# A change to a kernel

A Trainium2 kernel in raw Bass for eight cores. Each change is traced through the code before it is run; then its result is given, and at the end why.

## The inputs

From the reference program:

~~~python
kernel_name = 'mk_early_fusion_d1_tok_img256_7d6ab7'
~~~

The reference program's inputs, by name, type and shape, before any split over the cores:

~~~text
x: float32 [4, 256, 64, 64]
txt: float32 [4, 512, 256]
L0_tok_bases: float32 [256, 3]
L0_tok_W_spline: float32 [256, 768]
L0_tok_b_spline: float32 [256]
L0_tok_W_base: float32 [256, 256]
L0_tok_b_base: float32 [256]
L0_attn_t: float32 [4]
L0_attn_w_qkv: float32 [256, 384]
L0_attn_mem_kv: float32 [2, 4, 32, 4]
L0_attn_w_out: float32 [128, 256]
L0_attn_b_out: float32 [256]
L0_attn_g_out: float32 [256]
L0_attn_g_pre: float32 [256]
L0_ffn_W_ih: float32 [1024, 256]
L0_ffn_W_hh: float32 [1024, 256]
L0_ffn_b_ih: float32 [1024]
L0_ffn_b_hh: float32 [1024]
L0_ffn_W_lin: float32 [2, 256]
L0_ffn_b_lin: float32 [2]
L0_ffn_fw_att: float32 [1, 256]
L0_ffn_bw_att: float32 [1, 256]
~~~

## The kernel

This version passes the check below. Parts that the changes do not touch are left out, as marked.

~~~python
import concourse.bass as bass
from concourse import mybir
from contextlib import ExitStack
F32 = mybir.dt.float32
F16 = mybir.dt.float16
I32 = mybir.dt.int32
ALU = mybir.AluOpType
ACT = mybir.ActivationFunctionType
AX = mybir.AxisListType
CORES = 8
P = 128
E = 256
HALVES = E // P
HEADS, DH, MEM = 4, 32, 4
NB = 3
CH = 256
TPC = CH // P
LN_EPS = 1e-5
NORM_MIN = 1e-12
ROOT_E = float(E) ** 0.5
W_SCALE = 2.0 ** 9
H_SCALE = 2.0 ** 10
GATE_SCALE = W_SCALE * H_SCALE
SEGMENTS = 72
WARM = 56
GROUP = 3
COLS_X = SEGMENTS + 2
JOINT_TOL = 2.0 ** -17
GATES = (2, 0, 1, 3)
def reach(engine, semaphore, value):
    if value > 0:
        engine.wait_ge(semaphore, value)
G2 = 2
COLS = SEGMENTS * GROUP
X_PARTS = ((1, 0), (0, 0), (0, 1))
X_BLOCKS = [(half, pair, g) for half in range(HALVES) for pair in range(2) for g in range(G2)]
X_WORK = [(*b, kc, wp, xp) for b in X_BLOCKS for kc in range(HALVES) for wp, xp in X_PARTS]
def gate_view(bank):
    return bank[:, 0:G2 * COLS].rearrange("p (g t k) -> p g t k", g=G2, t=GROUP)
def x_product(pe, bank, wih, xr, work, l0, k0, segs, first):
    half, pair, g, kc, wp, xp = work
    return pe.matmul(gate_view(bank)[:, g, :, segs], wih[:, wp, kc, half * 4 + pair * 2 + g, :],
                     xr[:, xp, kc, l0:l0 + GROUP, k0 + segs.start:k0 + segs.stop],
                     start=(first and g == 0 and kc == 0 and (wp, xp) == X_PARTS[0]), stop=False, skip_group_check=True)
def token_phase(nc, keep, args):
    (x, txt, bases, w_spline, b_spline, w_base, b_base, w_qkv, mem_k, mem_v, w_out, b_out, g_out, g_pre,
     w_ih, w_hh, b_ih, b_hh) = args
    rows, xr_words, xr, hid, ident, ones = [keep[k] for k in ("rows", "xr_words", "xr", "hid", "ident", "ones")]
    wih, whh = keep["wih"], keep["whh"]
    T = x.shape[1] + txt.shape[0]
    CI, CT = x.shape[1] // CH, txt.shape[0] // CH
    C = CI + CT
    ORDER = [*range(CI, C), *range(CI)]
    WIDE = 4
    WC = WIDE * P
    N = T // WC
    AHEAD = 3
    assert N * WC == T
    EARLY = N - 2
    BLOCKS = [N - 1, *range(N - 1)]
    FIRST = EARLY * WC // CH
    COPIES = "ssvsvsvvv"
    assert CT * CH == WC and len(COPIES) == N
    with ExitStack() as ctx:
        def sb(name, shape, dt=F32):
            return ctx.enter_context(nc.sbuf_tensor(name, shape, dt))
        def sem(name):
            return ctx.enter_context(nc.semaphore(name))
        wsp = sb("wsp", [P, 2, NB, HALVES, E], F16)
        wba = sb("wba", [P, HALVES, E])
        wqkv = sb("wqkv", [P, 2, HALVES, 3 * P], F16)
# ... lines 72 to 89 left out
        ones16 = sb("ones16", [P, P], F16)
# ... lines 91 to 108 left out
        unT = sb("unT", [P, 2, HALVES * CH], F16)
# ... lines 110 to 123 left out
        wminus = [sb(f"wminus{i}", [P, WIDE]) for i in range(2)]
        wshift = [sb(f"wshift{i}", [P, WIDE]) for i in range(2)]
        wvar = sb("wvar", [P, WIDE])
        wrstd = [sb(f"wrstd{i}", [P, WIDE]) for i in range(2)]
        bank = keep["bank"]
        p_tok = bank[0:2]
        p_uT, p_k, p_q, p_v, p_qT, p_c = bank[2:8]
        p_eT = bank[0:2]
        p_mem = bank[2]
        p_y, p_yg = bank[0:2], bank[2:4]
        p_wT = [[bank[4], bank[5]], [bank[6], bank[7]]]
        squares = sb("squares", [P, WIDE, E])
        wun_both = sb("wun_both", [P, 2, WIDE, E])
# ... lines 137 to 143 left out
        v_all = xr_words[:, 0:T].rearrange("p (t d) -> p t d", d=P)
# ... lines 145 to 180 left out
        scale_ready = sem("scale_ready")
        un_ready = sem("un_ready")
        s_ready = sem("s_ready")
        uT_psum = sem("uT_psum")
        uT_ready = sem("uT_ready")
        k_psum = sem("k_psum")
        q_psum = sem("q_psum")
        v_psum = sem("v_psum")
        k_kept = sem("k_kept")
        v_kept = sem("v_kept")
        kstep = sem("kstep")
        qstep = sem("qstep")
        qs_ready = sem("qs_ready")
        q_exp = sem("q_exp")
        qn_ready = sem("qn_ready")
# ... lines 196 to 237 left out
        PARTS = ((1, 0), (0, 0), (0, 1))
        SPLINES = (NB - 1, *range(NB - 1))
        POOL_NB = NB - 1
        STEPS = 5
        SPLIT = 2 * HALVES * STEPS
        def chunk(c, width=CH):
            return slice(c * width, (c + 1) * width)
        def tiles(c, per=TPC):
            return slice(c * per, (c + 1) * per)
        LSEG = T // SEGMENTS
        KSEG = WC // LSEG
        assert KSEG * LSEG == WC
        def xr_cols(part, h, j):
            return xr[:, part, h, 0:LSEG, 1 + j * KSEG:1 + (j + 1) * KSEG]
        def by_segment(p_w):
            return p_w[:].rearrange("p (k l) -> p l k", l=LSEG)
        def slot(c):
            return 1 if c == C - 1 else 0
        def slots(c):
            return slice(slot(c) * TPC, (slot(c) + 1) * TPC)
        def copied(n):
            return (eT_act if COPIES[n] == "s" else eT_dve), COPIES[:n + 1].count(COPIES[n])
        def load_text(eng, c):
            eng.dma_start(rows[:, tiles(c), :], txt[chunk(c - CI), :].rearrange("(t p) d -> p t d", p=P))\
                .then_inc(txt_in[c - CI], 16)
        block = ctx.enter_context(nc.Block())
        @block.sync
        def _(sp):
            def load_x(k):
                reach(sp, silu_ready, k - 1)
                reach(sp, spline_ready, (k - 1) * NB)
                sp.dma_start(xc[k % 2][:], x[:, chunk(k)].rearrange("(h p) n -> p h n", p=P)).then_inc(x_in[k % 2], 16)
            sp.dma_start(hbase[:], bases).then_inc(hbase_in, 16)
            load_x(0)
            for j in SPLINES:
                sp.dma_start(wsp32[:, j], w_spline[:, j]).then_inc(wsp_in[j], 16)
            sp.dma_start(gpre[:], g_pre).then_inc(wqkv_in, 16)
            load_text(sp, CI)
            sp.dma_start(wba[:], w_base).then_inc(wba_in, 16)
            sp.dma_start(wqkv32, w_qkv).then_inc(wqkv_in, 16)
            for dst, src in ((bias_rows[0:1, 0, :], b_spline), (bias_rows[0:1, 1, :], b_base)):
                sp.dma_start(dst, src).then_inc(bias_rows_in, 16)
            load_x(1)
            load_text(sp, CI + 1)
            load_x(2)
            sp.dma_start(staged[:, 1], w_ih).then_inc(lstm_in, 16)
            sp.dma_start(wlast, w_ih[P - 1:P, HALVES - 1].rearrange("o m c -> o (m c)").broadcast_to([P, 8 * P]))\
                .then_inc(lstm_in, 16)
            sp.dma_start(hh_bias[:], b_hh).then_inc(lstm_in, 16)
            sp.wait_ge(wqkv_ready, HALVES)
            sp.dma_start(gate_bias, b_ih).then_inc(lstm_in, 16)
            load_x(3)
            sp.dma_start(staged[:, 0], w_hh).then_inc(whh_in, 16)
            for dst, src in ((wo, w_out), (mk, mem_k), (mv, mem_v), (bo, b_out.broadcast_to([P, E])),
                             (go, g_out.broadcast_to([P, E]))):
                sp.dma_start(dst[:], src).then_inc(weights_in, 16)
            for k in range(4, CI):
                load_x(k)
                if k == 7:
                    sp.wait_ge(bias_sum, 1)
                    sp.wait_ge(last_out, HALVES)
                    sp.dma_start(staged[P - 1:P, 1, HALVES - 1].rearrange("o m c -> o (m c)"), gate_bias)\
                        .then_inc(bias_in, 16)
        @block.gpsimd
        def _(pool):
# ... lines 303 to 307 left out
            pool.memset(w_row[:], W_SCALE).then_inc(consts, 1)
            pool.memset(ones16[:], 1.0).then_inc(consts, 1)
            pool.wait_ge(consts, 7)
            pool.affine_select(out=ident[:], in_=ident[:], compare_op=ALU.not_equal, fill=1.0, base=0,
# ... lines 312 to 316 left out
            def last_feature_out(k):
                pool.wait_ge(lstm_in, 4 * 16)
                w = staged[:, 1, k].rearrange("p m c -> p (m c)")
                pool.tensor_tensor(w, w, wlast, ALU.subtract).then_inc(last_out, 1)
# ... lines 321 to 338 left out
            def splines_low(k):
                reach(pool, tok_psum, k - 1)
                for n, j in enumerate(SPLINES):
                    if n > 0:
                        pool.wait_ge(spline_ready, k * NB + n + 1)
                        pool.tensor_tensor(spl_parts[k % 2][:, 1, j], spl[:, j], spl_parts[k % 2][:, 0, j], ALU.subtract)\
                            .then_inc(low_pool, 1)
# ... lines 346 to 348 left out
            def norm_powers(c):
                pool.wait_ge(roots_in, 2 * c + 2)
                pool.tensor_tensor(proot[slot(c)][:], vroot[slot(c)][:], expo[:], ALU.pow).then_inc(roots, 1)
            def residual_rows(c):
                pool.wait_ge(un_ready, c + 1)
                pool.wait_ge(scale_ready, 2 * c + 2)
                for t in range(TPC):
                    row = rows[:, ORDER[c] * TPC + t, :]
                    pool.tensor_scalar(row, row, sone[c % 2][:, t:t + 1], smean[c % 2][:, t:t + 1], ALU.mult, ALU.add)\
                        .then_inc(s_ready, 1)
# ... lines 359 to 405 left out
                    reach(pool, h1_ready, k - 1)
                    pool.tensor_tensor(rn[k % 2][:], sumsq[k % 3][:], root_expo[:], ALU.pow).then_inc(rn_ready, 1)
        @block.scalar
        def _(act):
            def rows_high(c):
                act.wait_ge(uT_psum, c + 1)
                reach(act, v_psum, c)
                act.activation(unT[:, 0], p_uT[:], ACT.Copy).then_inc(uhi_ready, 1)
            def splines(k, c):
                act.wait_ge(x_in[k % 2], 16 * (k // 2 + 1))
                reach(act, tok_psum, k - 1)
                reach(act, silu_ready, k)
                act.activation(slu[k % 2][:], xc[k % 2][:], ACT.Tanh, scale=0.5).then_inc(tanh_ready, 1)
                for n, j in enumerate(SPLINES):
                    reach(act, *((spl_low, k) if n == 0 else (low_pool, k * POOL_NB)))
                    for h in range(HALVES):
                        for dst in (spl[:, j, h, :], spl_parts[k % 2][:, 0, j, h, :]):
                            ins = act.activation(dst, xc[k % 2][:, h, :], ACT.Tanh, scale=hbase[:, h, j:j + 1])
                    ins.then_inc(spline_ready, 1)
                    if n == 0 and c >= 0:
                        rows_high(c)
# ... lines 427 to 430 left out
            act.wait_ge(wba_in, 16)
            act.activation(wba[:], wba[:], ACT.Copy, scale=0.5 * W_SCALE).then_inc(wba_ready, 1)
            act.wait_ge(gpre_ready, 1)
            act.wait_ge(wqkv_in, 2 * 16)
            for h in range(HALVES):
                act.activation(wqkv[:, 0, h, :], wqkv32[:, h, :], ACT.Copy, scale=gpre[:, h:h + 1]).then_inc(wqkv_step, 1)
            def keys(c):
                act.wait_ge(k_psum, c + 1)
                act.activation(kT_all[:, chunk(ORDER[c])], p_k[:, 0:CH], ACT.Copy, scale=1.0 / W_SCALE).then_inc(k_kept, 1)
            def values(c):
                act.wait_ge(v_psum, c + 1)
                act.activation(v_all[:, tiles(ORDER[c]), :].rearrange("p t d -> p (t d)"), p_v[:, 0:CH], ACT.Copy,
                               scale=1.0 / W_SCALE).then_inc(v_kept, 1)
            def queries_exp(c):
                act.wait_ge(qs_ready, c + 1)
                act.activation(qt[c % 2][:], qt[c % 2][:], ACT.Exp, scale=1.0 / W_SCALE).then_inc(q_exp, 1)
            def keys_exp(n):
                late = int(n >= EARLY)
                act.activation(kT_all[:, chunk(BLOCKS[n], WC)], kT_all[:, chunk(BLOCKS[n], WC)], ACT.Exp,
                               bias=kneg[:, late:late + 1], accum_out=zparts[:, n:n + 1]).then_inc(ek_ready, 1)
            def keys_copied(n):
                act.wait_ge(e_psum, n + 1)
                act.activation(ekT[n % 2].rearrange("p t d -> p (t d)"), p_eT[n % 2][:], ACT.Copy).then_inc(eT_act, 1)
            def queries_kept(c):
                act.wait_ge(qT_psum, c + 1)
                act.activation(qT_all[:, chunk(ORDER[c])], p_qT[:, 0:CH], ACT.Copy).then_inc(qT_ready, 1)
            for i in range(1, C - 1):
                if i >= 3:
# ... lines 459 to 498 left out
            act.wait_ge(weights_in, 16 * 5)
            act.activation(bo[:], bo[:], ACT.Copy, scale=1.0 / HEADS).then_inc(out_scaled, 1)
            act.activation(go[:], go[:], ACT.Copy, scale=ROOT_E).then_inc(out_scaled, 1)
            act.wait_ge(cT_psum, 1)
            act.activation(cT[:], p_c[:, 0:P], ACT.Copy).then_inc(cT_ready, 1)
            def rows_kept(j):
                act.wait_ge(wT_psum, j + 1)
                for h in range(1 if j == N - 2 else HALVES):
                    act.activation(xr_cols(0, h, j), by_segment(p_wT[j % 2][h]), ACT.Copy, scale=H_SCALE)\
                        .then_inc(xhi_ready, 1)
# ... lines 509 to 534 left out
        def _(pe):
# ... lines 536 to 554 left out
            def first_tokens():
                def product(t, j, h, wp, sp):
                    pe.matmul(p_tok[0][:, chunk(t, E)], spl_parts[0][:, sp, j, h, chunk(t, P)], wsp[:, wp, j, h, :],
                              start=(t == 0 and h == 0 and j == SPLINES[0] and (wp, sp) == PARTS[0]), stop=False,
                              skip_group_check=True)
# ... lines 560 to 572 left out
                for r in range(2):
                    mm = pe.matmul(p_c[:, 0:E], w_row[:], bias_rows[0:1, r, :], start=False, stop=(r == 1))
                mm.then_inc(bias_psum, 1)
                for n, j in enumerate(SPLINES):
                    pe.wait_ge(*((spl_low, 1) if n == 0 else (low_pool, n)))
# ... lines 578 to 588 left out
            def turned_queries(c):
                pe.wait_ge(qn_ready, c + 1)
                reach(pe, qT_ready, c)
                for t in range(TPC):
                    mm = pe.transpose(p_qT[:, chunk(t, P)], qt[c % 2][:, t, :], ident[:])
                mm.then_inc(qT_psum, 1)
            def turned_rows(c):
                pe.wait_ge(un_ready, c + 1)
                for h in range(HALVES):
                    for t in range(TPC):
                        mm = pe.transpose(p_uT[:, h * CH + t * P:h * CH + (t + 1) * P],
                                          un[c % 2][:, t, h * P:(h + 1) * P], ident[:])
                mm.then_inc(uT_psum, 1)
            def keys_queries_values(c):
                pe.wait_ge(uT_ready, c + 1)
                if c == 0:
                    pe.wait_ge(wqkv_ready, HALVES)
                reach(pe, k_kept, c)
                for h in range(HALVES):
                    for wp, up in PARTS:
                        mm = pe.matmul(p_k[:, 0:CH], wqkv[:, wp, h, P:2 * P], unT[:, up, chunk(h)],
                                       start=(h == 0 and (wp, up) == PARTS[0]), stop=(h == 1 and (wp, up) == PARTS[2]))
                mm.then_inc(k_psum, 1)
                for part, dst, taken, done in ((0, p_q, qs_ready, q_psum), (2, p_v, v_kept, v_psum)):
                    reach(pe, taken, c)
                    for t in range(TPC):
                        for h in range(HALVES):
                            for wp, up in PARTS:
                                mm = pe.matmul(dst[:, chunk(t, P)], unT[:, up, h * CH + t * P:h * CH + (t + 1) * P],
                                               wqkv[:, wp, h, part * P:(part + 1) * P],
                                               start=(h == 0 and (wp, up) == PARTS[0]),
                                               stop=(h == 1 and (wp, up) == PARTS[2]))
                    mm.then_inc(done, 1)
            def turned_keys(n):
                pe.wait_ge(ek_ready, n + 1)
                if n < 2:
                    pe.wait_ge(h_taken, CI - 1 + n)
                for t in range(WIDE):
                    mm = pe.transpose(p_eT[n % 2][:, chunk(t, P)], kT_all[:, BLOCKS[n] * WC + t * P:BLOCKS[n] * WC + (t + 1) * P],
                                      ident[:])
                mm.then_inc(e_psum, 1)
            def context(n):
                pe.wait_ge(*copied(n))
                late = n >= EARLY
                if n == EARLY:
                    pe.wait_ge(k_kept, C)
                pe.wait_ge(v_kept, C if late else FIRST)
                for t in range(WIDE):
                    mm = pe.matmul((p_k if late else p_c)[:, 0:P], ekT[n % 2][:, t, :], v_all[:, BLOCKS[n] * WIDE + t, :],
                                   start=(n in (0, EARLY) and t == 0), stop=(n in (EARLY - 1, N - 1) and t == WIDE - 1))
                return mm
            def spare(n, into=p_v):
                for _ in range(n):
                    pe.matmul(into[:], ones16[:], wsp[:, 0, 0].rearrange("p h e -> p (h e)"), start=True, stop=True)
            for _ in range(16):
                pe.matmul(p_v[:], ones16[:], ones16[:].unsqueeze(1).broadcast_to([P, 4, P]), start=True, stop=True)
            for i in range(C - 1):
                k = i - 1
                if k == 0:
                    first_tokens().then_inc(tok_psum, 1)
                elif 0 < k < CI:
                    reach(pe, h_taken, k - 1)
# ... lines 651 to 689 left out
            pe.wait_ge(cn_ready, 1)
            pe.transpose(p_c[:, 0:P], cnorm[:], ident[:]).then_inc(cT_psum, 1)
            spare(1)
            pe.wait_ge(cT_ready, 1)
            pe.matmul(p_c[:, P:P + E], cT[:], wo[:], start=True, stop=True).then_inc(cw_psum, 1)
            spare(2)
            pe.wait_ge(cw_ready, 1)
            def out_rows(j, mat, dst, taken, done):
                reach(pe, taken, j)
                pe.wait_ge(qT_ready, C if j == N - 2 else C - 1)
                for t in range(WIDE):
                    mm = pe.matmul(dst[t // 2][:, chunk(t % 2, E)], qT_all[:, j * WC + t * P:j * WC + (t + 1) * P],
                                   mat[:], start=True, stop=True)
                    if t % 2 == 1:
                        mm.then_inc(done, 1)
            out_rows(0, cw, p_y, sq_ready, y_psum)
            turned_queries(C - 1)
            pe.wait_ge(cwg_ready, 1)
            out_rows(0, cwg, p_yg, h1_ready, yg_psum)
            def projected(segs, first):
                pe.wait_ge(xlo_ready, (segs.stop - 1) // KSEG)
                for work in X_WORK:
                    half, pair = work[:2]
                    x_product(pe, bank[half * 2 + pair], wih, xr, work, LSEG - WARM, 0, segs, first)
            for j in range(1 - AHEAD, N + 1):
# ... lines 715 to 718 left out
                if j >= 1:
                    c = j - 1
                    reach(pe, xlo_ready, c - 1)
                    for t in range(WIDE):
                        pe.wait_ge(*((wun_ready, c * (WIDE - 1) + t + 1) if t < WIDE - 1 else (wun_pool, c + 1)))
                        for h in range(HALVES):
                            mm = pe.transpose(p_wT[c % 2][h][:, chunk(t, P)], wun[c % 2][:, t, h * P:(h + 1) * P],
                                              ident[:])
                    mm.then_inc(wT_psum, 1)
                    if c == N - 3:
                        pe.wait_ge(sq_ready, N)
# ... lines 730 to 737 left out
        def _(dve):
            G = TPC * HEADS
            dve.wait_ge(hbase_in, 16)
            dve.tensor_scalar(hbase[:], hbase[:], 0.5, None, ALU.mult).then_inc(hbase_ready, 1)
            def spline_weights(n):
                j = SPLINES[n]
                dve.wait_ge(wsp_in[j], 16)
                dve.tensor_scalar(wsp[:, 0, j], wsp32[:, j], 0.5 * W_SCALE, None, ALU.mult).then_inc(wsp_step, 1)
                dve.wait_ge(wsp_step, n + 1)
                dve.scalar_tensor_tensor(wsp[:, 1, j], wsp32[:, j], 0.5 * W_SCALE, wsp[:, 0, j], ALU.mult, ALU.subtract)\
                    .then_inc(wsp_ready, 1)
            def image_parts(k):
                dve.wait_ge(tanh_ready, k + 1)
                dve.scalar_tensor_tensor(slu[k % 2][:], slu[k % 2][:], 1.0, xc[k % 2][:], ALU.add, ALU.mult)\
                    .then_inc(silu_ready, 1)
                j = SPLINES[0]
                dve.wait_ge(spline_ready, k * NB + 1)
                dve.tensor_tensor(spl_parts[k % 2][:, 1, j], spl[:, j], spl_parts[k % 2][:, 0, j], ALU.subtract)\
                    .then_inc(spl_low, 1)
# ... lines 757 to 762 left out
            def take(k):
                if k == 0:
                    dve.wait_ge(bias_psum, 1)
                    dve.tensor_scalar(tok_bias[:], p_c[:, 0:E], 1.0 / W_SCALE, None, ALU.mult).then_inc(tok_bias_ready, 1)
                    dve.wait_ge(tok_bias_ready, 1)
                dve.wait_ge(tok_psum, k + 1)
                dve.scalar_tensor_tensor(rows[:, tiles(k), :], p_tok[k % 2][:].rearrange("p (t e) -> p t e", e=E),
                                         1.0 / W_SCALE, tok_bias[:].unsqueeze(1).broadcast_to([P, TPC, E]), ALU.mult,
                                         ALU.add).then_inc(h_taken, 1)
            def rows_low(c):
                dve.wait_ge(uhi_ready, c + 1)
                dve.tensor_tensor(unT[:, 1], p_uT[:], unT[:, 0], ALU.subtract).then_inc(uT_ready, 1)
            def queries(d, q3, qt3):
                dve.wait_ge(q_psum, d + 1)
                dve.tensor_reduce(qmax[:], q3, AX.X, ALU.max).then_inc(qstep, 1)
                dve.wait_ge(qstep, 3 * d + 1)
                reach(dve, qT_psum, d - 1)
                dve.tensor_tensor(qt3, q3, qmax[:].unsqueeze(2).broadcast_to([P, G, DH]), ALU.subtract)\
                    .then_inc(qs_ready, 1)
            def keys_max(d):
                dve.wait_ge(k_kept, d + 1)
                dve.tensor_reduce(kmx[:, d:d + 1], kT_all[:, chunk(ORDER[d])], AX.X, ALU.max).then_inc(kstep, 1)
            def row_stats(c):
                here = rows[:, tiles(ORDER[c]), :]
                if c < CT:
                    dve.wait_ge(txt_in[c], 16)
                else:
                    dve.wait_ge(h_taken, c - CT + 1)
                for t in range(TPC):
                    dve.bn_stats(stats[:, slot(c) * TPC + t, :], here[:, t, :]).then_inc(stat_a, 1)
                dve.wait_ge(stat_a, (c + 1) * TPC)
                for t in range(TPC):
                    dve.bn_aggr(mvar[:, slot(c) * TPC + t, :], stats[:, slot(c) * TPC + t, :]).then_inc(stat_b, 1)
                dve.wait_ge(stat_b, (c + 1) * TPC)
                root = vroot[slot(c)]
                dve.tensor_scalar(root[:, 0, :], mvar[:, slots(c), 1], LN_EPS, None, ALU.add).then_inc(roots_in, 1)
                dve.wait_ge(roots_in, 2 * c + 1)
                dve.scalar_tensor_tensor(root[:, 1, :], root[:, 0, :], (NORM_MIN / ROOT_E) ** 2, mvar[:, slots(c), 1],
                                         ALU.mult, ALU.max).then_inc(roots_in, 1)
            def normed_rows(c):
                here = rows[:, tiles(ORDER[c]), :]
                root = proot[slot(c)]
                dve.wait_ge(roots, c + 1)
                reach(dve, uT_psum, c - 1)
                for t in range(TPC):
                    ins = dve.tensor_scalar(un[c % 2][:, t, :], here[:, t, :], mvar[:, slot(c) * TPC + t, 0:1],
                                            root[:, 1, t:t + 1], ALU.subtract, ALU.mult)
                ins.then_inc(un_ready, 1)
                reach(dve, s_ready, (c - 1) * TPC)
                dve.tensor_scalar(sone[c % 2][:], root[:, 0, :], 1.0, None, ALU.add).then_inc(scale_ready, 1)
                dve.scalar_tensor_tensor(smean[c % 2][:], mvar[:, slots(c), 0], -1.0, root[:, 0, :], ALU.mult,
                                         ALU.mult).then_inc(scale_ready, 1)
            q3 = p_q[:, 0:CH].rearrange("p (g d) -> p g d", d=DH)
            def qt3(d):
                return qt[d % 2][:].rearrange("p t (g d) -> p (t g) d", d=DH)
            def queries_share(d):
                dve.wait_ge(q_exp, d + 1)
                dve.tensor_reduce(qsum[:], qt3(d), AX.X, ALU.add).then_inc(qstep, 1)
                dve.wait_ge(qstep, 3 * d + 2)
                dve.reciprocal(qsum[:], qsum[:]).then_inc(qstep, 1)
                dve.wait_ge(qstep, 3 * d + 3)
                dve.tensor_tensor(qt3(d), qt3(d), qsum[:].unsqueeze(2).broadcast_to([P, G, DH]), ALU.mult)\
                    .then_inc(qn_ready, 1)
            def keys_copied(n):
                dve.wait_ge(e_psum, n + 1)
                dve.tensor_copy(ekT[n % 2].rearrange("p t d -> p (t d)"), p_eT[n % 2][:]).then_inc(eT_dve, 1)
            for i in range(1, C - 1):
                c = i - 1
                row_stats(c)
                d = i - 2
                if d >= 0:
                    queries(d, q3, qt3(d))
                    keys_max(d)
                if d == FIRST:
                    dve.tensor_reduce(kmax[:, 0:1], kmx[:, 0:FIRST], AX.X, ALU.max).then_inc(kneg_early, 1)
                    dve.wait_ge(kneg_early, 1)
                    dve.tensor_scalar(kneg[:, 0:1], kmax[:, 0:1], -1.0, None, ALU.mult).then_inc(kneg_early, 1)
                normed_rows(c)
# ... lines 841 to 853 left out
                    take(i - CT)
                rows_low(c)
            row_stats(C - 2)
            take(CI - 1)
            row_stats(C - 1)
            normed_rows(C - 2)
            queries(C - 3, q3, qt3(C - 3))
            keys_max(C - 3)
            rows_low(C - 2)
            normed_rows(C - 1)
            queries_share(C - 3)
            keys_copied(2)
            queries(C - 2, q3, qt3(C - 2))
            rows_low(C - 1)
            keys_copied(4)
            keys_max(C - 2)
            queries_share(C - 2)
            keys_max(C - 1)
            dve.wait_ge(kstep, C + 1)
            dve.tensor_reduce(kmax[:, 1:2], kmx[:], AX.X, ALU.max).then_inc(kstep, 1)
            dve.wait_ge(kstep, C + 2)
            dve.tensor_scalar(kneg[:, 1:2], kmax[:, 1:2], -1.0, None, ALU.mult).then_inc(kstep, 1)
            queries(C - 1, q3, qt3(C - 1))
            keys_copied(6)
            dve.wait_ge(ek_ready, N)
            dve.wait_ge(mem_exp, 1)
            dve.tensor_reduce(zsum[:, 0:1], zparts[:, 0:EARLY], AX.X, ALU.add).then_inc(zstep, 1)
            dve.tensor_reduce(zsum[:, 1:2], zparts[:, EARLY:N + 1], AX.X, ALU.add).then_inc(zstep, 1)
            dve.wait_ge(zstep, 2)
# ... lines 883 to 891 left out
            dve.wait_ge(early_psum, 1)
            dve.tensor_scalar(csum[:], p_c[:, 0:P], fade[:, 0:1], None, ALU.mult).then_inc(csum_ready, 1)
            dve.wait_ge(c_psum, 1)
            dve.wait_ge(csum_ready, 1)
            dve.tensor_tensor(csum[:], csum[:], p_k[:, 0:P], ALU.add).then_inc(csum_ready, 1)
            dve.wait_ge(zstep, 4)
            dve.wait_ge(csum_ready, 2)
# ... lines 899 to 901 left out
            dve.wait_ge(cw_psum, 1)
            dve.tensor_tensor(cw[:], p_c[:, P:P + E], bo[:], ALU.add).then_inc(cw_ready, 1)
            dve.wait_ge(cw_ready, 1)
            dve.tensor_tensor(cwg[:], cw[:], go[:], ALU.mult).then_inc(cwg_ready, 1)
            queries_share(C - 1)
            def xhi(j):
                dve.wait_ge(wT_psum, j + 1)
                dve.tensor_scalar(xr_cols(0, 1, j), by_segment(p_wT[j % 2][1]), H_SCALE, None, ALU.mult).then_inc(xhi_dve, 1)
            def xlo(j, h):
                if j == N - 2 and h == 1:
                    dve.wait_ge(xhi_dve, 1)
                else:
                    dve.wait_ge(xhi_ready, j * HALVES + h + 1 - int(j == N - 1))
                return dve.scalar_tensor_tensor(xr_cols(1, h, j), by_segment(p_wT[j % 2][h]), H_SCALE, xr_cols(0, h, j), ALU.mult,
                                                ALU.subtract)
            for j in range(N):
# ... lines 918 to 928 left out
                for t in range(WIDE):
                    dve.bn_stats(stats[:, t, :], rows[:, j * WIDE + t, :]).then_inc(wstat_a, 1)
                if j >= 3 and j != N - 1:
                    xlo(j - 3, 1).then_inc(xlo_ready, 1)
# ... lines 933 to 944 left out
def scan_phase(nc, keep, w_lin, b_lin, fw, bw, out, T):
    xr, hid, ones, rows, ident = [keep[k] for k in ("xr", "hid", "ones", "rows", "ident")]
# ... lines 947 to 949 left out
    S, L = SEGMENTS, T // SEGMENTS
    EARLY_SEGS = keep["early_segs"]
    STEPS = WARM + L
    N_GROUPS = STEPS // GROUP
    assert S * L == T and STEPS % GROUP == 0 and G2 * COLS <= 512 and L % 2 == 0
    assert WARM <= L
    with ExitStack() as ctx:
        def sb(name, shape, dt=F32):
            return ctx.enter_context(nc.sbuf_tensor(name, shape, dt))
        def sem(name):
            return ctx.enter_context(nc.semaphore(name))
# ... lines 961 to 971 left out
        OUT = 512
        N = T // OUT
        TILES = OUT // P
        AHEAD = 3
# ... lines 976 to 981 left out
        TURNS = [0, 1, N - 1, *range(2, N - 1)]
        LATE_STORES = (N - 3, N - 1)
        def cols(n):
            return slice(n * OUT, (n + 1) * OUT)
        def done_rows(n):
            return inc[:, cols(n)].rearrange("p (t d) -> p t d", d=P)
        def out_rows(n):
            return out[cols(n), :].rearrange("(t p) d -> p t d", p=P)
        def res_rows(n):
            return rows[:, n * TILES:(n + 1) * TILES, 0:P]
# ... lines 992 to 996 left out
        def gates(s, half, pair):
            return gate_view(gp[s][half][pair])
        def hid_at(half, t):
            return hid[:, half, :].rearrange("p (k l) -> p k l", l=L)[:, :, t - WARM]
        def full_at(half, t):
            return hid_at(half, t) if t >= WARM else warm_h[:, half, :]
        def full_h(eng, h, dst, n):
            return eng.tensor_tensor(dst, fo[:, h, 1, 0:n, 1], tc[:, h, 0:n], ALU.mult)
        wlin = sb("wlin", [P, HALVES, 2])
# ... lines 1006 to 1056 left out
        PARTS = ((1, 0), (0, 0), (0, 1))
        HIGH, LOW = PARTS[:2], PARTS[2]
        block = ctx.enter_context(nc.Block())
        @block.gpsimd
        def _(pool):
            pool.memset(fo[:, :, 0, :, 0], 0.0).then_inc(zeroed, 1)
            pool.memset(cpair[:, :, 0, 1::2], 0.0).then_inc(zeroed, 1)
            def small():
                pool.wait_ge(small_in, 64)
                pool.tensor_tensor(wd1[:], wlin[:, :, 1], wlin[:, :, 0], ALU.subtract).then_inc(small_ready, 1)
                pool.tensor_tensor(margin[:], blin[:, 0:1], blin[:, 1:2], ALU.subtract).then_inc(small_ready, 1)
                pool.tensor_scalar(nfw[:], fwt[:], -1.0, None, ALU.mult).then_inc(small_ready, 1)
                pool.tensor_tensor(fmb[:], fwt[:], bwt[:], ALU.subtract).then_inc(small_ready, 1)
                pool.wait_ge(small_ready, 4)
                pool.tensor_copy(wdiff[:], wd1[:].unsqueeze(2).broadcast_to([P, HALVES, P])).then_inc(small_ready, 1)
            def wrapped(part):
                pool.tensor_copy(xr[:, part, :, L, 0:S], xr[:, part, :, 0, 1:S + 1]).then_inc(wrap_row, 1)
            for t in range(STEPS):
                for h in range(HALVES):
                    pool.wait_ge(tc_ready[h], t + 1)
                    reach(pool, h2_out[h], t)
                    full_h(pool, h, full_at(h, t), S).then_inc(h_out[h], 1)
                if t in (4, 6):
                    wrapped((t - 4) // 2)
                elif t == 8:
                    small()
            for n in range(N):
                if n < N - 1:
                    pool.wait_ge(twice_ready, n + 1)
                    pool.wait_ge(share_ready, n + 1)
                    pool.tensor_tensor(sums[:, cols(n)], sums[:, cols(n)], share[n % AHEAD][:], ALU.add)\
                        .then_inc(weighted, 1)
                if n >= 1:
                    m = n - 1
                    pool.wait_ge(weighted, m + 1)
                    pool.wait_ge(incs_ready, m + 1)
                    pool.tensor_tensor(sums[:, cols(m)], sums[:, cols(m)], incs[m % AHEAD][:], ALU.add)\
                        .then_inc(part_sum, 1)
        @block.sync
        def _(sp):
            for dst, src in ((wlin, w_lin), (blin, b_lin.broadcast_to([P, 2])), (fwt, fw), (bwt, bw)):
                sp.dma_start(dst[:], src).then_inc(small_in, 16)
            for m in range(N):
                if m not in LATE_STORES:
                    sp.wait_ge(rows_ready, m + 1)
                    sp.dma_start(out_rows(TURNS[m]), done_rows(TURNS[m])).then_inc(stored, 16)
            sp.wait_ge(stored, 16 * N)
        @block.scalar
        def _(act):
            def gate_gi(h, s, k, n):
                return act.activation(gi[:, h, :, 0:n], gates(s, h, 0)[:, :, k, 0:n], ACT.Tanh, scale=1.0 / GATE_SCALE)
            def gate_fo(h, s, k, n):
                return act.activation(fo[:, h, :, 0:n, 1], gates(s, h, 1)[:, :, k, 0:n], ACT.Sigmoid,
                                      scale=1.0 / GATE_SCALE)
            def tanh_c(h, new, n):
                return act.activation(tc[:, h, 0:n], cpair[:, h, new, 1:2 * n:2], ACT.Tanh, scale=0.5)
            for t in range(STEPS):
# ... lines 1114 to 1120 left out
                for h in range(HALVES):
                    act.wait_ge(c_new[h], t + 1)
                    tanh_c(h, (t + 1) % 2, S).then_inc(tc_ready[h], 1)
            act.activation(p_ones[:, 0:1], ones[:, 0:1], ACT.Copy).then_inc(ones_ready, 1)
            act.wait_ge(h_out[0], STEPS)
            act.wait_ge(small_ready, 5)
# ... lines 1127 to 1170 left out
        def _(pe):
            def x_matmul(grp, work):
                half, pair = work[:2]
                t0 = grp * GROUP
                l0, k0 = (t0 + L - WARM, 0) if t0 < WARM else (t0 - WARM, 1)
                segs = slice(EARLY_SEGS, S) if grp == 0 else slice(0, S)
                return x_product(pe, gp[grp % 2][half][pair], wih, xr, work, l0, k0, segs, grp > 0)
            PER_PAIR = len(X_WORK) // 4
            for n, work in enumerate(X_WORK):
                last = x_matmul(0, work)
                if n % PER_PAIR == PER_PAIR - 1:
                    half, pair = work[:2]
                    last.then_inc((gi_psum, fo_psum)[pair][half], 1)
            def spare(n, into=gp[1 - (N_GROUPS - 1) % 2][0][0]):
                for _ in range(n):
                    pe.matmul(into[:], wih[:, 0, 0, 0, :],
                              wih[:, 0, 1, 0:4, :].rearrange("p m c -> p (m c)"), start=True, stop=True)
            def next_group(t):
                grp, k = t // GROUP + 1, t % GROUP
                if grp < N_GROUPS:
                    if grp * GROUP < WARM < (grp + 1) * GROUP and k == 0:
                        pe.wait_ge(wrap_row, 2)
                    for work in X_WORK[len(X_WORK) * k // GROUP:len(X_WORK) * (k + 1) // GROUP]:
                        x_matmul(grp, work)
                else:
                    spare(3 if t < STEPS - 1 else 7)
            next_group(0)
            GI, FO = (0, 1), (2, 3)
            for t in range(1, STEPS):
                s, k, par = t // GROUP % 2, t % GROUP, t % 2
                def products(parts, kc, half, gates_of):
                    for part in parts:
                        for m in gates_of:
                            last = pe.matmul(gates(s, half, m // 2)[:, m % 2, k, :], whh[:, part[0], kc, half * 4 + m, :],
                                             hop[:, par, part[1], kc, :], start=False, stop=False, skip_group_check=True)
                    return last
# ... lines 1207 to 1221 left out
                products(PARTS, 0, 1, FO)
                products(PARTS, 1, 1, FO).then_inc(fo_psum[1], 1)
                next_group(t)
            def logits(n):
                for kc in range(HALVES):
                    mm = pe.matmul(p_logit[n % AHEAD][:], wdiff[:, kc, :], hid[:, kc, cols(n)], start=(kc == 0),
                                   stop=(kc == HALVES - 1))
                return mm
            def turned(n, m):
                for t in range(TILES):
                    mm = pe.transpose(p_part[m % 4][:, t * P:(t + 1) * P],
                                      sums[:, n * OUT + t * P:n * OUT + (t + 1) * P], ident[:])
                return mm
# ... lines 1235 to 1237 left out
            for n in range(N):
                reach(pe, w_ready, n - AHEAD + 1)
                logits(n).then_inc(logit_psum, 1)
                if n == 1:
                    pe.wait_ge(joint_step, 5)
                    pe.matmul(p_part[3][:, 0:1], ones[:], holds[:], start=True, stop=True).then_inc(joint_sum, 1)
            spare(18, p_part[0])
            for m, n in enumerate(TURNS):
# ... lines 1246 to 1282 left out
            def i_times_g(h, par, n):
                return dve.scalar_tensor_tensor(cpair[:, h, par, 2:2 * n + 2:2], gi[:, h, 1, 0:n], 1.0,
                                                gi[:, h, 0, 0:n], ALU.add, ALU.mult)
            def new_c(h, par, n):
                return dve.tensor_tensor_scan(cpair[:, h, 1 - par, 0:2 * n],
                                              fo[:, h, 0, 0:n, :].rearrange("p k two -> p (k two)"),
                                              cpair[:, h, par, 1:2 * n + 1], 0.0, ALU.mult, ALU.add)
            def high_h(h, new, n):
                return dve.scalar_tensor_tensor(hop[:, new, 0, h, 0:n], fo[:, h, 1, 0:n, 1], H_SCALE, tc[:, h, 0:n],
                                                ALU.mult, ALU.mult)
            def low_h(h, new, src, n):
                return dve.scalar_tensor_tensor(hop[:, new, 1, h, 0:n], src, H_SCALE, hop[:, new, 0, h, 0:n],
                                                ALU.mult, ALU.subtract)
# ... lines 1296 to 1332 left out
            def chosen(n):
                return dve.scalar_tensor_tensor(w[n % AHEAD][:], p_logit[n % AHEAD][:], margin[:, 0:1],
                                                hid[:, 0, cols(n)], ALU.is_gt, ALU.mult)
            def summed(n):
                start = inc[:, n * OUT - 1:n * OUT] if n else 0.0
                return dve.tensor_tensor_scan(inc[:, cols(n)], p_ones[:, 0:1].broadcast_to([P, OUT]),
                                              w[n % AHEAD][:], start, ALU.mult, ALU.add)
            def added(n, m):
                return dve.tensor_tensor(done_rows(n), p_part[m % 4][:].rearrange("p (t d) -> p t d", d=P), res_rows(n),
                                         ALU.add)
# ... lines 1343 to 1414 left out
def build(nc, x, txt, bases, w_spline, b_spline, w_base, b_base, w_qkv, mem_k, mem_v, w_out, b_out, g_out, g_pre,
          w_ih, w_hh, b_ih, b_hh, w_lin, b_lin, fw, bw, out):
    T = x.shape[1] + txt.shape[0]
    L = T // SEGMENTS
    with ExitStack() as ctx:
        def sb(name, shape, dt=F32):
            return ctx.enter_context(nc.sbuf_tensor(name, shape, dt))
        xr_words = sb("xr_words", [P, HALVES * (L + 1) * COLS_X])
        keep = {
            "rows": sb("rows", [P, T // P, E]),
# ... lines 1425 to 1427 left out
            "bank": [ctx.enter_context(nc.psum_tensor(f"bank{i}", [P, 512], F32)) for i in range(8)],
# ... lines 1429 to 1438 left out
        }
        token_phase(nc, keep, (x, txt, bases, w_spline, b_spline, w_base, b_base, w_qkv, mem_k, mem_v, w_out, b_out,
                               g_out, g_pre, w_ih, w_hh, b_ih, b_hh))
        scan_phase(nc, keep, w_lin, b_lin, fw, bw, out, T)
def layout(inputs):
    import numpy as np
    a = {k: np.asarray(v) for k, v in inputs.items()}
    B, C = a["x"].shape[0], a["x"].shape[1]
    def rows(w):
        return np.ascontiguousarray(w.reshape(HALVES, P, -1).transpose(1, 0, 2))
    def weights(order):
        def features(w, axis):
            halves = np.split(w, HALVES, axis=axis)
            return np.concatenate([halves[h] for h in order], axis=axis)
        def gate_tiles(w):
            v = w.reshape(4, HALVES, P, HALVES, P)[list(GATES)][:, order][:, :, :, order]
            return np.ascontiguousarray(v.transpose(4, 3, 1, 0, 2).reshape(P, HALVES, 8, P))
        def gate_row(b):
            return np.ascontiguousarray(b.reshape(4, HALVES, P)[list(GATES)][:, order].transpose(1, 0, 2)
                                        .reshape(1, 8 * P))
        def row(v):
            return np.ascontiguousarray(features(v.reshape(1, E), 1))
        def column(v):
            return np.ascontiguousarray(features(v.reshape(E), 0).reshape(HALVES, P).T)
        return {
            "bases": rows(a["L0_tok_bases"]),
            "w_spline": np.ascontiguousarray(features(a["L0_tok_W_spline"], 0).T.reshape(HALVES, P, NB, E)
                                             .transpose(1, 2, 0, 3)),
            "b_spline": row(a["L0_tok_b_spline"]),
            "w_base": rows(features(a["L0_tok_W_base"], 0).T),
            "b_base": row(a["L0_tok_b_base"]),
            "w_qkv": rows(features(a["L0_attn_w_qkv"], 0)),
            "mem_k": np.ascontiguousarray(a["L0_attn_mem_kv"][0].reshape(P, MEM)),
            "mem_v": np.ascontiguousarray(a["L0_attn_mem_kv"][1].reshape(P, MEM).T),
            "w_out": np.ascontiguousarray(features(a["L0_attn_w_out"], 1)),
            "b_out": row(a["L0_attn_b_out"]),
            "g_out": row(a["L0_attn_g_out"]),
            "g_pre": column(a["L0_attn_g_pre"]),
            "w_ih": gate_tiles(a["L0_ffn_W_ih"]),
            "w_hh": gate_tiles(a["L0_ffn_W_hh"]),
            "b_ih": gate_row(a["L0_ffn_b_ih"]),
            "b_hh": gate_row(a["L0_ffn_b_hh"]),
            "w_lin": rows(features(a["L0_ffn_W_lin"], 1).T),
            "b_lin": a["L0_ffn_b_lin"].reshape(1, 2),
            "fw": np.ascontiguousarray(column(a["L0_ffn_fw_att"])[:, 0:1]),
            "bw": np.ascontiguousarray(column(a["L0_ffn_bw_att"])[:, 0:1]),
        }
    orders = [[p, 1 - p] for p in range(HALVES)]
    shared = [weights(order) for order in orders]
    maps = []
    for core in range(CORES):
# ... lines 1490 to 1495 left out
def kernel(**inputs):
# ... lines 1497 to 1500 left out
    T = maps[0]["x"].shape[1] + maps[0]["txt"].shape[0]
    nc = bacc.Bacc("TRN2", target_bir_lowering=False, num_devices=CORES)
    args = [nc.dram_tensor(name, v.shape, mybir.dt.from_np(v.dtype), kind="ExternalInput").ap()
            for name, v in maps[0].items()]
    args.append(nc.dram_tensor("out", (T, P), F32, kind="ExternalOutput").ap())
# ... lines 1506 to 1510 left out
~~~

## The check

Each version is built for the chip and then run in the instruction-level simulator with its race detector on. The run must end, and the outputs must be finite and agree with the reference within bounds. A version can fail by a data race, a semaphore race, a deadlock, NaN or inf, wrong values, a read of memory that it has not written, or a refusal by the build. The simulator fills memory that was never written with NaN and refuses most reads of bytes that still belong to an earlier tile.

## Change 1, to the kernel above

~~~diff
--- before.py
+++ after.py
@@ -127,7 +127,7 @@
         wrstd = [sb(f"wrstd{i}", [P, WIDE]) for i in range(2)]
         bank = keep["bank"]
         p_tok = bank[0:2]
-        p_uT, p_k, p_q, p_v, p_qT, p_c = bank[2:8]
+        p_uT, p_k, *p_qv, p_qT, p_c = bank[2:8]
         p_eT = bank[0:2]
         p_mem = bank[2]
         p_y, p_yg = bank[0:2], bank[2:4]
@@ -184,8 +184,7 @@
         uT_psum = sem("uT_psum")
         uT_ready = sem("uT_ready")
         k_psum = sem("k_psum")
-        q_psum = sem("q_psum")
-        v_psum = sem("v_psum")
+        qv_psum = sem("qv_psum")
         k_kept = sem("k_kept")
         v_kept = sem("v_kept")
         kstep = sem("kstep")
@@ -409,7 +408,7 @@
         def _(act):
             def rows_high(c):
                 act.wait_ge(uT_psum, c + 1)
-                reach(act, v_psum, c)
+                reach(act, qv_psum, c)
                 act.activation(unT[:, 0], p_uT[:], ACT.Copy).then_inc(uhi_ready, 1)
             def splines(k, c):
                 act.wait_ge(x_in[k % 2], 16 * (k // 2 + 1))
@@ -438,8 +437,8 @@
                 act.wait_ge(k_psum, c + 1)
                 act.activation(kT_all[:, chunk(ORDER[c])], p_k[:, 0:CH], ACT.Copy, scale=1.0 / W_SCALE).then_inc(k_kept, 1)
             def values(c):
-                act.wait_ge(v_psum, c + 1)
-                act.activation(v_all[:, tiles(ORDER[c]), :].rearrange("p t d -> p (t d)"), p_v[:, 0:CH], ACT.Copy,
+                act.wait_ge(qv_psum, c + 1)
+                act.activation(v_all[:, tiles(ORDER[c]), :].rearrange("p t d -> p (t d)"), p_qv[c % 2][:, CH:2 * CH], ACT.Copy,
                                scale=1.0 / W_SCALE).then_inc(v_kept, 1)
             def queries_exp(c):
                 act.wait_ge(qs_ready, c + 1)
@@ -606,19 +605,20 @@
                 reach(pe, k_kept, c)
                 for h in range(HALVES):
                     for wp, up in PARTS:
-                        mm = pe.matmul(p_k[:, 0:CH], wqkv[:, wp, h, P:2 * P], unT[:, up, chunk(h)],
+                        mm = pe.matmul(p_k[:, 0:CH], wqkv[:, wp, h, 0:P], unT[:, up, chunk(h)],
                                        start=(h == 0 and (wp, up) == PARTS[0]), stop=(h == 1 and (wp, up) == PARTS[2]))
                 mm.then_inc(k_psum, 1)
-                for part, dst, taken, done in ((0, p_q, qs_ready, q_psum), (2, p_v, v_kept, v_psum)):
-                    reach(pe, taken, c)
-                    for t in range(TPC):
-                        for h in range(HALVES):
-                            for wp, up in PARTS:
-                                mm = pe.matmul(dst[:, chunk(t, P)], unT[:, up, h * CH + t * P:h * CH + (t + 1) * P],
-                                               wqkv[:, wp, h, part * P:(part + 1) * P],
-                                               start=(h == 0 and (wp, up) == PARTS[0]),
-                                               stop=(h == 1 and (wp, up) == PARTS[2]))
-                    mm.then_inc(done, 1)
+                reach(pe, qs_ready, c - 1)
+                reach(pe, v_kept, c - 1)
+                for t in range(TPC):
+                    both = p_qv[c % 2][:].rearrange("p (a t d) -> p t a d", a=2, t=TPC)[:, t]
+                    for h in range(HALVES):
+                        for wp, up in PARTS:
+                            mm = pe.matmul(both, unT[:, up, h * CH + t * P:h * CH + (t + 1) * P],
+                                           wqkv[:, wp, h, P:3 * P],
+                                           start=(t == 0 and h == 0 and (wp, up) == PARTS[0]),
+                                           stop=(t == TPC - 1 and h == 1 and (wp, up) == PARTS[2]), skip_group_check=True)
+                mm.then_inc(qv_psum, 1)
             def turned_keys(n):
                 pe.wait_ge(ek_ready, n + 1)
                 if n < 2:
@@ -637,11 +637,11 @@
                     mm = pe.matmul((p_k if late else p_c)[:, 0:P], ekT[n % 2][:, t, :], v_all[:, BLOCKS[n] * WIDE + t, :],
                                    start=(n in (0, EARLY) and t == 0), stop=(n in (EARLY - 1, N - 1) and t == WIDE - 1))
                 return mm
-            def spare(n, into=p_v):
+            def spare(n, into=p_qv[C % 2]):
                 for _ in range(n):
                     pe.matmul(into[:], ones16[:], wsp[:, 0, 0].rearrange("p h e -> p (h e)"), start=True, stop=True)
             for _ in range(16):
-                pe.matmul(p_v[:], ones16[:], ones16[:].unsqueeze(1).broadcast_to([P, 4, P]), start=True, stop=True)
+                pe.matmul(p_qv[0][:], ones16[:], ones16[:].unsqueeze(1).broadcast_to([P, 4, P]), start=True, stop=True)
             for i in range(C - 1):
                 k = i - 1
                 if k == 0:
@@ -773,7 +773,7 @@
                 dve.wait_ge(uhi_ready, c + 1)
                 dve.tensor_tensor(unT[:, 1], p_uT[:], unT[:, 0], ALU.subtract).then_inc(uT_ready, 1)
             def queries(d, q3, qt3):
-                dve.wait_ge(q_psum, d + 1)
+                dve.wait_ge(qv_psum, d + 1)
                 dve.tensor_reduce(qmax[:], q3, AX.X, ALU.max).then_inc(qstep, 1)
                 dve.wait_ge(qstep, 3 * d + 1)
                 reach(dve, qT_psum, d - 1)
@@ -812,7 +812,8 @@
                 dve.tensor_scalar(sone[c % 2][:], root[:, 0, :], 1.0, None, ALU.add).then_inc(scale_ready, 1)
                 dve.scalar_tensor_tensor(smean[c % 2][:], mvar[:, slots(c), 0], -1.0, root[:, 0, :], ALU.mult,
                                          ALU.mult).then_inc(scale_ready, 1)
-            q3 = p_q[:, 0:CH].rearrange("p (g d) -> p g d", d=DH)
+            def q3(d):
+                return p_qv[d % 2][:, 0:CH].rearrange("p (g d) -> p g d", d=DH)
             def qt3(d):
                 return qt[d % 2][:].rearrange("p t (g d) -> p (t g) d", d=DH)
             def queries_share(d):
@@ -831,7 +832,7 @@
                 row_stats(c)
                 d = i - 2
                 if d >= 0:
-                    queries(d, q3, qt3(d))
+                    queries(d, q3(d), qt3(d))
                     keys_max(d)
                 if d == FIRST:
                     dve.tensor_reduce(kmax[:, 0:1], kmx[:, 0:FIRST], AX.X, ALU.max).then_inc(kneg_early, 1)
@@ -857,13 +858,13 @@
             take(CI - 1)
             row_stats(C - 1)
             normed_rows(C - 2)
-            queries(C - 3, q3, qt3(C - 3))
+            queries(C - 3, q3(C - 3), qt3(C - 3))
             keys_max(C - 3)
             rows_low(C - 2)
             normed_rows(C - 1)
             queries_share(C - 3)
             keys_copied(2)
-            queries(C - 2, q3, qt3(C - 2))
+            queries(C - 2, q3(C - 2), qt3(C - 2))
             rows_low(C - 1)
             keys_copied(4)
             keys_max(C - 2)
@@ -873,7 +874,7 @@
             dve.tensor_reduce(kmax[:, 1:2], kmx[:], AX.X, ALU.max).then_inc(kstep, 1)
             dve.wait_ge(kstep, C + 2)
             dve.tensor_scalar(kneg[:, 1:2], kmax[:, 1:2], -1.0, None, ALU.mult).then_inc(kstep, 1)
-            queries(C - 1, q3, qt3(C - 1))
+            queries(C - 1, q3(C - 1), qt3(C - 1))
             keys_copied(6)
             dve.wait_ge(ek_ready, N)
             dve.wait_ge(mem_exp, 1)
@@ -1446,6 +1447,9 @@
     B, C = a["x"].shape[0], a["x"].shape[1]
     def rows(w):
         return np.ascontiguousarray(w.reshape(HALVES, P, -1).transpose(1, 0, 2))
+    def key_first(w):
+        q, k, v = np.split(w, 3, axis=1)
+        return np.concatenate([k, q, v], axis=1)
     def weights(order):
         def features(w, axis):
             halves = np.split(w, HALVES, axis=axis)
@@ -1467,7 +1471,7 @@
             "b_spline": row(a["L0_tok_b_spline"]),
             "w_base": rows(features(a["L0_tok_W_base"], 0).T),
             "b_base": row(a["L0_tok_b_base"]),
-            "w_qkv": rows(features(a["L0_attn_w_qkv"], 0)),
+            "w_qkv": rows(key_first(features(a["L0_attn_w_qkv"], 0))),
             "mem_k": np.ascontiguousarray(a["L0_attn_mem_kv"][0].reshape(P, MEM)),
             "mem_v": np.ascontiguousarray(a["L0_attn_mem_kv"][1].reshape(P, MEM).T),
             "w_out": np.ascontiguousarray(features(a["L0_attn_w_out"], 1)),
~~~

### Trace

**Step 1. The hunks in order.**
- Unpacking: `p_uT, p_k, *p_qv, p_qT, p_c = bank[2:8]`. The star takes two of six banks.
- Semaphores: `q_psum` and `v_psum` become `qv_psum`.
- `rows_high`: the guard on `unT[:, 0]` becomes `qv_psum >= c`.
- `values`: reads `p_qv[c % 2][:, CH:2 * CH]`.
- PE: K uses weight columns 0:128. Q and V become one product over columns 128:384, with waits on `qs_ready` and `v_kept` at c - 1.
- `spare` and the warm-up: both write bank 4 where they wrote bank 5.
- DVE: `queries` waits on `qv_psum`, and `q3` becomes a function of d.
- Host: `key_first` reorders the columns of `w_qkv`.

**Step 2. Banks and sizes.** `N = T // WC`, and `len(COPIES) == N` gives N = 9, so T = 4608. `CT * CH == WC` gives CT = 2, so CI = 16 and C = 18. The unpacking gives p_uT = bank 2, p_k = bank 3, p_qv = [bank 4, bank 5], p_qT = bank 6, p_c = bank 7. The banks outside the pair keep their names. `p_wT` still covers 4 to 7.

**Step 3. Does the host order match the device slices?** `np.split(w, 3, axis=1)` on 384 columns gives q, k, v of 128 each, rejoined as k, q, v. `features(..., 0)` permutes rows only. The device takes K from `0:P` and Q then V from `P:3 * P`. The printed ACT pass over `wqkv32[:, h, :]` scales per partition, so column order does not matter to it. The values agree, and the DRAM shape is unchanged.

**Step 4. Is the output pattern right?** `"p (a t d) -> p t a d"` with a = 2, t = 2 splits 512 columns into d = 128. For t = 0, `both` covers columns 0:128 and 256:384; for t = 1, 128:256 and 384:512. The moving operand has 256 columns, q then v. Q therefore lands in 0:256 in tile order and V in 256:512, exactly what `q3(d)` and `values` read. The pattern steps one partition in dim 0, stays in one bank and writes fp32; both operands are F16 in SBUF. The shapes are legal.

**Step 5. Do the accumulation flags hold when two tiles share a bank?** `start` is set only at t = 0, h = 0, first part. The Trainium skill's PSUM page says that such a matmul clears the written-bits of the whole bank over the quadrants it writes. The remaining t = 0 products add in 0:128 and 256:384. The first product at t = 1 finds clear bits in its columns and overwrites, and the next five add. The groups have disjoint columns and no second start occurs. Leftovers of the warm-up in bank 4 are cleared by c = 0. The sums are right.

**Step 6. Can PE overwrite a bank that is still being read?**
- c = 0 and c = 1: `reach` values are -1 and 0, so no wait. The two banks are fresh, and the warm-up writes precede on the same queue.
- c = 2 (bank 4): `qs_ready >= 1` and `v_kept >= 1`. `qs_ready` is incremented by the subtraction that is the last reader of Q(0). `v_kept` is incremented by the copy of V(0).
- c = 9 (bank 5): both at 8, so chunks 0 to 7 are read, including 7, the last user of bank 5.
- c = 17 (bank 5): both at 16, covering chunk 15.

The two-slot distance equals the number of slots.

**Step 7. Is `unT` safe?** `rows_high(c)` waits `qv_psum >= c`, incremented by the last matmul of chunk c - 1. PE matmuls complete in program order, so the K products before it have also read. `rows_low(c)` follows through `uhi_ready`. This closes both halves of `unT`.

**Step 8. Can the merged semaphore confuse or block?** Only PE increments `qv_psum`, once per chunk, and both readers wait for c + 1. The PE waits are one chunk weaker than before; Q(c) stands behind `v_kept >= c - 1`, and that needs only `values(c - 2)`. `values(c - 2)` needs `qv_psum` at c - 1, already produced. For this wait to deadlock, ACT would have to place `values(c - 2)` behind something requiring PE work that comes after the wait, such as Q(c). The ACT schedule is left out. Nothing printed forms such a cycle.

**Step 9. Do DVE and ACT now read one bank together?** DVE reads Q(c) at 0:256 twice; ACT reads V(c) at 256:512 in the same bank and all quadrants. Both can start on `qv_psum >= c + 1`. The skill's PSUM page counts two reads by different engines in one bank and quadrant as a collision. The bytes are disjoint and neither access writes, so no memory hazard exists in the ordinary sense. An order exists if ACT calls `queries_exp(c)` before `values(c)`, since it waits `qs_ready >= c + 1`. Lines 459 to 498 hold that order and are left out. This stays open, and is the main risk.

**Step 10. Does `spare` hit live data?** `C % 2` is 0, so it writes bank 4, last used by chunk 16. `queries(C - 1)`, which runs late, reads bank 5 and is not touched. On DVE, `queries(C - 2)` precedes `keys_copied(4)`, and `context(4)` waits `eT_dve >= 2`. DVE is a strict FIFO, but that alone is not completion; `queries_share(C - 2)` comes later. The semaphore of the DVE increment at `keys_copied(4)` comes from an instruction dispatched after the subtraction. For V, `context(EARLY)` waits `v_kept >= C`. The calls in lines 651 to 689 are left out, so their exact places cannot be checked. The printed `spare(1)` and `spare(2)` come after `cn_ready`, well past these reads.

**Step 11. Later users of banks 4 and 5.** `p_wT` writes them in the rows loop. `turned_queries(C - 1)` stands before it and waits `qn_ready >= 18`, which follows every Q read. The late `context` calls wait `v_kept >= 18`, covering V in both banks. Closed.

**Step 12. Names.** In the printed lines no use of `p_q`, `p_v`, `q_psum` or `v_psum` remains. All six `queries` calls shown use `q3(...)`, and `q3` is defined before the first.

**Step 13. Weighing.** The arithmetic, layout, slot reuse and semaphore counts all agree. The riskiest new access is ACT's read of V beside DVE's read of Q in one bank; no printed line orders it, though `queries_exp` may. Next comes `spare` in bank 4. The rotation line that closes the overwrites is `reach(pe, qs_ready, c - 1)` with its `v_kept` partner. The forecast is a pass, with a bank conflict as the most likely failure.

Verdict before the run: it passes the check (chance of passing: 69 in 100).

### Result

The version failed with a data race.

~~~text
PsumBankConflict: PSUM bank conflict (core 0): Activation READ(bank4) and the earlier DVE READ(bank4) both use PSUM bank 4, partitions 0-31, and nothing orders them: the earlier instruction is DVE instruction #32 and engine Activation is only synchronized with DVE instructions through #25.
Prior Instruction I-3057 : DVE TensorReduce wait:S[qv_psum]>=1 out=[dt.float32@qmax_set:[[8, 128], [1, 8]]] in=[dt.float32@bank4_set:[[512, 128], [32, 8], [1, 32]]] op=AluOpType.max axis=AxisListType.X  update:S[qstep]++1
Current Instruction I-575 : ACT Activation wait:S[qv_psum]>=1 out=[dt.float32@xr_words_set+4096:[[9620, 128], [1, 256]]] in=[dt.float32@bank4_set+256:[[512, 128], [1, 256]], 0, 0.001953125, 0] func=ActivationFunctionType.Copy  update:S[v_kept]++1
  Fil
~~~

## Trying a fix

Step 9 found this: DVE #32, the `qstep` reduce of `queries(0)`, and ACT's `values(0)` copy both read bank 4 after `qv_psum>=1`. ACT knows DVE only through #25. A repair that keeps both readers on this bank must order the reads; `v_kept` in `queries` leaves the ACT queue free of new waits.

~~~diff
--- before.py
+++ after.py
@@ -775,4 +775,5 @@
             def queries(d, q3, qt3):
                 dve.wait_ge(qv_psum, d + 1)
+                dve.wait_ge(v_kept, d + 1)
                 dve.tensor_reduce(qmax[:], q3, AX.X, ALU.max).then_inc(qstep, 1)
                 dve.wait_ge(qstep, 3 * d + 1)
~~~

Both DVE reads of chunk d now follow ACT's V copy, and the existing PE waits order the bank's reuse after both. ACT reached `values(0)` knowing DVE only through #25, so that copy likely needs nothing from `queries(0)`. The new risk is a deadlock in the left-out ACT tail, if something there needs `queries(c)` before `values(c)`. A conflict of `spare` in bank 4 could also have been hidden. A pass is the likelier outcome. Chance of passing: 76 in 100.

The patched version passed the check.

The pass confirms that `v_kept >= d + 1` orders ACT's V copy before both DVE reads of Q, and that no deadlock or `spare` conflict was hidden behind the first message. It does not confirm the chip, where the patched version was not run. The patch cures the fault and keeps the merged product. It gives up the overlap of the two reads within a chunk, which the two separate banks had allowed.

## Why change 1 failed

The deciding rule is in the message, and the Trainium skill's PSUM page states it too: two engines may not use one bank and quadrant together, even for two reads of disjoint columns. Before the change, separate banks for Q and V protected these lines, so neither reader needed to wait for the other.

A chip could be harmed wherever the two reads overlap in time (not run): the PSUM page measured ScalarE and VectorE reads of one bank and quadrant raising `PSUM_COLLISION`, mostly with wrong data read.

The trace in hindsight. Step 9 found the exact pair and the right rule, then left it open on "An order exists if ACT calls `queries_exp(c)` before `values(c)`". Step 13 turned that unproved condition into a pass, and the failed run shows that it does not hold for chunk 0. The change removed the only visible protection and added no wait to either reader. With no printed line giving the order, the conflict should have led the forecast.

Step 12 miscounts: there are four `queries` calls, not six.

Step 10 left the places of the `spare` calls in lines 651 to 689 open. The patched version keeps `spare` in bank 4, and its run reported no conflict there.

To carry over. When a change packs results for two engines into one PSUM bank, check every pair of accesses by different engines in one quadrant of that bank, reads against reads included, for a semaphore order, even where the columns are disjoint. If the only order would come from an unproved call sequence, do not count the conflict as ruled out.
